# Row one-hot construction: slot distance on the Scalar engine and a single compare on the Vector engine

A Trainium2 kernel in raw Bass, reviewed for correctness before it was run.

## The reference

~~~python
import numpy as np
import jax
import jax.numpy as jnp
def _softmax(x, axis=-1):
    return jax.nn.softmax(x, axis=axis)
def _gelu(x):
    return jax.nn.gelu(x, approximate=True)
def _silu(x):
    return jax.nn.silu(x)
def _sigmoid(x):
    return jax.nn.sigmoid(x)
def _layernorm(x, axis=-1, eps=1e-05):
    m = jnp.mean(x, axis=axis, keepdims=True)
    v = jnp.var(x, axis=axis, keepdims=True)
    return (x - m) / jnp.sqrt(v + eps)
def _scatter_add(tgt, idx, src, axis=0):
    return tgt.at[idx].add(src)
def _segment_sum(src, seg, n):
    return jax.ops.segment_sum(src, seg, n)
kernel_name = 'mk_adj_resnorm_d2_adj_r2_8bcbf5'
def setup_inputs(seed: int=0):
    np.random.seed(seed)
    _w = jnp.asarray
    def _rec_inputs():
        import jax
        import jax.numpy as jnp
        _gk = jax.random.key(seed)
        x = -0.003407 + 1.001 * jax.random.normal(jax.random.fold_in(_gk, 1), (512, 128), jnp.float32)
        _w = (1.0 + jnp.arange(512, dtype=jnp.float32)) ** (-0.5)
        _w = _w / _w.mean()
        _pij = jnp.clip(0.00390625 * _w[:, None] * _w[None, :], 0.0, 1.0)
        _a = jax.random.uniform(jax.random.fold_in(_gk, 2), (512, 512)) < _pij
        adj = _a.astype(jnp.int32)
        return (x, adj)
    x, adj = _rec_inputs()
    def _L0_gnn_setup():
        import jax, jax.numpy as jnp
        import numpy as np
        N = 512
        H = 128
        key = jax.random.key(seed)
        k1, k2, k3, k4, k5, k6, k7 = jax.random.split(key, 7)
        s = 1.0 / np.sqrt(H)
        node_features = jax.random.normal(k1, (N, H), dtype=jnp.float32)
        adjacency_matrix = jax.random.randint(k2, (N, N), 0, 2, dtype=jnp.int32)
        edge_table = jax.random.normal(k3, (N * N, H), dtype=jnp.float32)
        w_ih = jax.random.uniform(k4, (3 * H, H), minval=-s, maxval=s, dtype=jnp.float32)
        w_hh = jax.random.uniform(k5, (3 * H, H), minval=-s, maxval=s, dtype=jnp.float32)
        b_ih = jax.random.uniform(k6, (3 * H,), minval=-s, maxval=s, dtype=jnp.float32)
        b_hh = jax.random.uniform(k7, (3 * H,), minval=-s, maxval=s, dtype=jnp.float32)
        return {'node_features': node_features, 'adjacency_matrix': adjacency_matrix, 'edge_table': edge_table, 'w_ih': w_ih, 'w_hh': w_hh, 'b_ih': b_ih, 'b_hh': b_hh}
    _L0_gnn_all = _L0_gnn_setup()
    _L0_gnn_in = {k: v for k, v in _L0_gnn_all.items() if k in ('edge_table', 'w_ih', 'w_hh', 'b_ih', 'b_hh')}
    del _L0_gnn_all
    def _L1_gnn_setup():
        import jax, jax.numpy as jnp
        import numpy as np
        NUM_NODES = 3072
        INPUT_DIM = 128
        OUTPUT_DIM = 128
        NUM_HEADS = 4
        HEAD_DIM = OUTPUT_DIM // NUM_HEADS
        NEG_INF = -9000000000000000.0
        key = jax.random.key(seed)
        k_x, k_adj, k_W, k_a = jax.random.split(key, 4)
        x = jax.random.normal(k_x, (NUM_NODES, INPUT_DIM), dtype=jnp.float32)
        adj = jax.random.randint(k_adj, (NUM_NODES, NUM_NODES), 0, 2, dtype=jnp.int32)
        W = jax.random.uniform(k_W, (NUM_HEADS, INPUT_DIM, HEAD_DIM), dtype=jnp.float32, minval=-1.0, maxval=1.0) * np.sqrt(6.0 / INPUT_DIM)
        a = jax.random.uniform(k_a, (NUM_HEADS, 2 * HEAD_DIM, 1), dtype=jnp.float32, minval=-1.0, maxval=1.0) * np.sqrt(6.0 / (2 * HEAD_DIM))
        return {'x': x, 'adj': adj, 'W': W, 'a': a}
    _L1_gnn_all = _L1_gnn_setup()
    _L1_gnn_in = {k: v for k, v in _L1_gnn_all.items() if k in ('W', 'a')}
    del _L1_gnn_all
    return {'x': x, 'adj': adj, 'L0_gnn_edge_table': _L0_gnn_in['edge_table'], 'L0_gnn_w_ih': _L0_gnn_in['w_ih'], 'L0_gnn_w_hh': _L0_gnn_in['w_hh'], 'L0_gnn_b_ih': _L0_gnn_in['b_ih'], 'L0_gnn_b_hh': _L0_gnn_in['b_hh'], 'L1_gnn_W': _L1_gnn_in['W'], 'L1_gnn_a': _L1_gnn_in['a']}
def reference(x, adj, L0_gnn_edge_table, L0_gnn_w_ih, L0_gnn_w_hh, L0_gnn_b_ih, L0_gnn_b_hh, L1_gnn_W, L1_gnn_a):
    import jax
    import jax.numpy as jnp
    def _L0_gnn_ref(node_features, adjacency_matrix, edge_table, w_ih, w_hh, b_ih, b_hh):
        import jax, jax.numpy as jnp
        import numpy as np
        N = 512
        H = 128
        n, h = node_features.shape
        T = edge_table.reshape(n, n, h)
        adj = adjacency_matrix.astype(node_features.dtype)
        agg = jnp.einsum('ij,jh,ijh->ih', adj, node_features, T)
        gi = agg @ w_ih.T + b_ih
        gh = node_features @ w_hh.T + b_hh
        ir, iz, in_ = jnp.split(gi, 3, axis=-1)
        hr, hz, hn = jnp.split(gh, 3, axis=-1)
        r = jax.nn.sigmoid(ir + hr)
        z = jax.nn.sigmoid(iz + hz)
        nn_ = jnp.tanh(in_ + r * hn)
        return (1.0 - z) * nn_ + z * node_features
    def _L1_gnn_ref(x, adj, W, a):
        import jax, jax.numpy as jnp
        import numpy as np
        NUM_NODES = 3072
        INPUT_DIM = 128
        OUTPUT_DIM = 128
        NUM_HEADS = 4
        HEAD_DIM = OUTPUT_DIM // NUM_HEADS
        NEG_INF = -9000000000000000.0
        H, Din, d = W.shape
        N = x.shape[0]
        h = jnp.einsum('ni,hid->hnd', x, W)
        a_dst = a[:, :d, 0]
        a_src = a[:, d:, 0]
        s_dst = jnp.einsum('hnd,hd->hn', h, a_dst)
        s_src = jnp.einsum('hnd,hd->hn', h, a_src)
        energy = jax.nn.leaky_relu(s_src[:, :, None] + s_dst[:, None, :], negative_slope=0.2)
        energy = jnp.where(adj[None] > 0, energy, NEG_INF)
        attention = jax.nn.softmax(energy, axis=-1)
        h_prime = jnp.einsum('hij,hjd->hid', attention, h)
        return jnp.reshape(h_prime, (N, H * d))
    x = _layernorm(x + _L0_gnn_ref(x, adj, L0_gnn_edge_table, L0_gnn_w_ih, L0_gnn_w_hh, L0_gnn_b_ih, L0_gnn_b_hh), axis=-1)
    x = _layernorm(x + _L1_gnn_ref(x, adj, L1_gnn_W, L1_gnn_a), axis=-1)
    return x
_drawn_inputs = setup_inputs
def setup_inputs(seed=0):
    import zlib
    import numpy as np
    out = dict(_drawn_inputs(seed))
    spreads = {}
    factors = {'L0_gnn_b_ih': 2.838, 'L0_gnn_b_hh': 4.706}
    for name, (base, spread) in spreads.items():
        noise = np.random.default_rng([zlib.crc32(name.encode()), seed]).standard_normal(out[name].shape)
        drawn = base * np.exp(spread * noise) if base else spread * noise
        out[name] = jnp.asarray(drawn.astype(out[name].dtype))
    for name, factor in factors.items():
        out[name] = (out[name] * factor).astype(out[name].dtype)
    return out
~~~

## The kernel before

This version passed the check below.

Parts that the change does not touch are left out, as marked.

~~~python
from contextlib import ExitStack
import concourse.bass as bass
from concourse import mybir
F32 = mybir.dt.float32
F16 = mybir.dt.float16
BF16 = mybir.dt.bfloat16
U32 = mybir.dt.uint32
I32 = mybir.dt.int32
ALU = mybir.AluOpType
ACT = mybir.ActivationFunctionType
P = 128
EPS = 1e-5
SLOPE = 0.2
NEG = -1e30
AX = mybir.AxisListType.X
CAP = 320
NC = 10
ORDER = (0, 1, 2, 3, 8, 4, 5, 6, 7, 9)
IDX = ((0,), (1,), (2, 3), (8,), (4, 5), (6, 7), (9,))
XGROUP = ((0, 1), (2, 3), (8,), (4, 5), (6, 7), (9,))
PAIRW = 2 * CAP + 64
def build_gnn(nc, x, x_turned, adj, adj_turned, edge_table, w_hh, w_ih, w_gat, w_gat_turned, columns, out):
    N, H = x.shape
    Q = N // P
    _, NH, D = w_gat.shape
    G = 4
    NBUF = 2
    NGROUP = N // G
    AHEAD = 2
    HV = H + NH
    assert H == P and NH * D == H and Q == 4
    with ExitStack() as ctx:
        def sb(name, shape, dt=F32):
            return ctx.enter_context(nc.sbuf_tensor(name, shape, dt))
        def ps(name, shape, dt=F32):
            return ctx.enter_context(nc.psum_tensor(name, shape, dt))
        def sem(name):
            return ctx.enter_context(nc.semaphore(name))
        x_parts = sb("x_parts", [P, 3, Q, H])
        x_il = x_parts[:, 0]
        x_flat = x_parts[:, 0:1].rearrange("p a q h -> p (a q h)")
        adj_i = sb("adj_i", [P, Q, N], I32)
        adj_t = sb("adj_t", [P, Q - 1, N], I32)
        wcat = sb("wcat", [P, H + 2 * NH])
        columns_sb = sb("columns_sb", [P, 8])
        a_col = columns_sb[:, 6:8]
        wcc = sb("wcc", [P, H + 2 * NH])
        bias_i = columns_sb[:, 0:3]
        bias_h = columns_sb[:, 3:6]
        bias_rz = sb("bias_rz", [P, 2])
        part128 = sb("part128", [P, P])
        ident = sb("ident", [P, P])
        ident16 = sb("ident16", [P, P], F16)
        upper16 = sb("upper16", [P, P], F16)
        upto16 = sb("upto16", [P, P], F16)
        step16 = sb("step16", [P, N], F16)
        headmask = sb("headmask", [P, NH])
        ones_f = sb("ones_f", [P, P])
        ones_adj = sb("ones_adj", [P, N], F16)
        slot_mid = sb("slot_mid", [P, CAP], F16)
        slot_mix = sb("slot_mix", [P, 2, 64], F16)
        slot0 = sb("slot0", [P, CAP], F16)
        jcol = sb("jcol", [P, Q], F16)
        icol = sb("icol", [P, 1], BF16)
        VS = 3 * P
        V0 = 64
        tile_off = sb("tile_off", [P, 2])
        row_w = sb("row_w", [P, Q * 20], F16)
        warm = sb("warm", [1, 8])
        prefix = sb("prefix", [P, N], F16)
        adj16 = sb("adj16", [P, N], F16)
        ones16 = sb("ones16", [P, 1], F16)
        adj_turn = sb("adj_turn", [P, Q - 1, N], F16)
        deg16 = sb("deg16", [P, Q], F16)
        tot_in = sb("tot_in", [P, 5, Q])
        margin = sb("margin", [P, 2, 3])
        totals = sb("totals", [P, 2 * Q])
        most = sb("most", [P, 1])
        both = sb("both", [P, 2])
        same = sb("same", [P, 1])
        flag = sb("flag", [P, 1], I32)
        held = sb("held", [P, 2, CAP], F16)
        rowhot = sb("rowhot", [P, 2 * PAIRW], F16)
        posm = sb("posm", [P, Q, N], F16)
        colhot = sb("colhot", [P, Q, Q * CAP], F16)
        eidx = sb("eidx", [P, NC], U32)
        edge = sb("edge", [P, NC, H])
        xr = sb("xr", [P, len(XGROUP), 4, P])
        eprod = sb("eprod", [P, NC, H])
        empty = sb("empty", [P, Q])
        empty16 = sb("empty16", [P, Q], F16)
        a_bd = sb("a_bd", [P, 2, NH])
        xT = sb("xT", [P, Q, P])
        whhT = sb("whhT", [P, 3, P])
        wT = sb("wT", [P, 4, P])
        aggT = sb("aggT", [P, Q, P])
        hn_sb = sb("hn_sb", [P, Q, P])
# ... lines 98 to 163 left out
        x_bank = [bank[4], bank[5]]
        base_bank = bank[6][:, 0:3]
        degree_bank = bank[4]
        rank_bank = bank[5]
# ... lines 168 to 173 left out
        def tile_at(t):
            return (t // 2) * PAIRW + (0, CAP + 64)[t % 2]
        def rows_of(t):
            return rowhot[:, tile_at(t):tile_at(t) + CAP]
        def rows_at(c):
            first = tile_at(c // 2) + (0, P, 64, P + 64)[c % 4]
# ... lines 180 to 186 left out
        def slots_of(c):
            if c < 8:
                first = (c // 4) * 2 * CAP + (0, 1, 3, 4)[c % 4] * P
            else:
                first = (c - 8) * 2 * CAP + 2 * P
            return slice(first, first + P)
        def cols_at(jb, c):
# ... lines 194 to 197 left out
        def group_of(c):
            return [c in cs for cs in XGROUP].index(True)
        def xg_at(c):
            k = group_of(c)
            return xr[:, k, XGROUP[k].index(c)]
        def rT_at(c, t):
            k = group_of(c)
            return xr[:, k, 2 + XGROUP[k].index(c) if c < 8 else 1 + t % 2]
        def hg_at(c):
            return (bank[0], bank[1], bank[7])[c // 4][:, (c % 4) * P:(c % 4 + 1) * P]
        s_x = sem("s_x"); s_adj = [sem(f"s_adj{q}") for q in range(Q)]; s_whh = sem("s_whh"); s_wih = sem("s_wih"); s_wg = sem("s_wg"); s_adjd = sem("s_adjd")
        s_cols = sem("s_cols"); s_one = sem("s_one")
        s_c0 = sem("s_c0"); s_cmask = sem("s_cmask"); s_cid = sem("s_cid"); s_ctri = sem("s_ctri"); s_slotc = sem("s_slotc")
        s_cidx = sem("s_cidx"); s_rw0 = sem("s_rw0"); s_rw = sem("s_rw"); s_head = sem("s_head"); s_tw = sem("s_tw")
        s_ones = sem("s_ones"); s_gap = sem("s_gap"); s_toff = sem("s_toff"); s_pad = sem("s_pad")
        s_scan = sem("s_scan"); s_base = sem("s_base"); s_basec = sem("s_basec"); s_held = sem("s_held"); s_bits = sem("s_bits"); s_deg = sem("s_deg")
        s_degp = sem("s_degp"); s_rank = sem("s_rank"); s_posT = sem("s_posT"); s_step = sem("s_step"); s_mid = sem("s_mid"); s_sum = sem("s_sum")
        s_pos = sem("s_pos"); s_row = sem("s_row"); s_sel = sem("s_sel"); s_col = sem("s_col")
        s_idxp = sem("s_idxp"); s_idx = sem("s_idx"); s_edge = [sem(f"s_edge{c}") for c in range(NC)]
        s_xres = sem("s_xres"); s_xlo = sem("s_xlo")
        s_xT = sem("s_xT")
        s_abd = sem("s_abd"); s_wap = sem("s_wap"); s_wa = sem("s_wa")
        s_sq = sem("s_sq"); s_totp = sem("s_totp"); s_flag = sem("s_flag"); s_emp = sem("s_emp"); s_emp16 = sem("s_emp16")
        s_rrp = sem("s_rrp"); s_rr = sem("s_rr"); s_new = sem("s_new")
        s_xg = sem("s_xg"); s_xgc = sem("s_xgc"); s_ep = sem("s_ep"); s_agg = sem("s_agg"); s_aggT = sem("s_aggT")
        s_gr = sem("s_gr"); s_gn = sem("s_gn"); s_gz = sem("s_gz"); s_tr = sem("s_tr"); s_tz = sem("s_tz")
        s_npre = sem("s_npre"); s_tn = sem("s_tn"); s_var = sem("s_var"); s_rstd = sem("s_rstd"); s_x1 = sem("s_x1"); s_yT = sem("s_yT"); s_yp = sem("s_yp"); s_hnp = sem("s_hnp"); s_hn = sem("s_hn"); s_brz = sem("s_brz")
        s_cmp = sem("s_cmp"); s_wcc = sem("s_wcc")
        s_x1Tp = sem("s_x1Tp"); s_x1T = sem("s_x1T"); s_proj = sem("s_proj"); s_u = sem("s_u"); s_u3 = sem("s_u3")
        s_h = sem("s_h"); s_hres = sem("s_hres"); s_hlo = sem("s_hlo")
        s_meanp = sem("s_meanp"); s_eps = sem("s_eps"); s_std = sem("s_std"); s_x1n = sem("s_x1n")
# ... lines 229 to 272 left out
        def _(pool):
            pool.wait_ge(s_c0, 4)
            nc.gpsimd.affine_select(out=upper16[:], in_=upper16[:], compare_op=ALU.is_ge, fill=1.0, base=0,
                                    pattern=[[-1, P]], channel_multiplier=1).then_inc(s_ctri, 1)
            nc.gpsimd.affine_select(out=ident16[:], in_=ident16[:], compare_op=ALU.not_equal, fill=1.0, base=0,
                                    pattern=[[-1, P]], channel_multiplier=1).then_inc(s_cid, 1)
            nc.gpsimd.affine_select(out=ident[:], in_=ident[:], compare_op=ALU.not_equal, fill=1.0, base=0,
                                    pattern=[[-1, P]], channel_multiplier=1).then_inc(s_cid, 1)
            nc.gpsimd.iota(slot0[:], [[1, CAP]], base=0, channel_multiplier=0,
                           allow_small_or_imprecise_dtypes=True).then_inc(s_slotc, 1)
            for hf in range(2):
                nc.gpsimd.iota(slot_mix[:, hf], [[1, 64]], base=(2 * P, 0)[hf], channel_multiplier=0,
                               allow_small_or_imprecise_dtypes=True).then_inc(s_slotc, 1)
            nc.gpsimd.iota(jcol[:], [[1, Q]], base=0, channel_multiplier=Q,
                           allow_small_or_imprecise_dtypes=True).then_inc(s_cidx, 1)
# ... lines 288 to 297 left out
            for e in range(len(IDX)):
                pool.wait_ge(s_idx, e + 1)
                for c in IDX[e]:
                    nc.gpsimd.indirect_dma_start(
                        out=edge[:, c], out_offset=None, in_=edge_table,
                        in_offset=bass.IndirectOffsetOnAxis(ap=eidx[:, c:c + 1], axis=0)).then_inc(s_edge[c], 16)
            pool.wait_ge(s_flag, 1)
# ... lines 305 to 315 left out
        def _(act):
            act.dma_start(columns_sb[:], columns).then_inc(s_cols, 16)
            act.wait_ge(s_pad, 1)
            nc.scalar.activation(warm[:, 1:2], warm[:, 0:1], ACT.Tanh)
            def bits(t):
                act.wait_ge(s_adj[t], 16)
                dst, src = (adj16[:], adj_i[:, 0]) if t == 0 else (adj_turn[:, t - 1], adj_t[:, t - 1])
                nc.scalar.activation(dst, src, ACT.Square, accum_out=tot_in[:, 3, t:t + 1]).then_inc(s_bits, 1)
            def keep_degree(t):
                if t > 0:
                    act.wait_ge(s_degp, t)
                    src = degree_bank[:, t:t + 1]
                else:
                    act.wait_ge(s_bits, Q)
                    src = tot_in[:, 3, 0:1]
                nc.scalar.copy(deg16[:, t:t + 1], src).then_inc(s_deg, 1)
            def positions(t):
                act.wait_ge(s_basec, t + 1)
                act.wait_ge(s_rank, t)
                nc.scalar.activation(posm[:, t], rank_bank, ACT.Identity, bias=tot_in[:, 1, t:t + 1]).then_inc(s_posT, 1)
            def sums(t):
                nc.scalar.activation(negm[:, t], adj_i[:, 0] if t == 0 else adj_t[:, t - 1], ACT.Copy, accum_out=tot_in[:, 4, t:t + 1]).then_inc(s_sum, 1)
            def keep_xr(k):
                act.wait_ge(s_xg, k + 1)
                n = 4 * P if len(XGROUP[k]) == 2 else 3 * P
                nc.scalar.copy(xr[:, k].rearrange("p f h -> p (f h)")[:, 0:n], x_bank[k % 2][:, 0:n]).then_inc(s_xgc, 1)
            bits(1)
            keep_degree(1)
            positions(1)
            bits(2)
            keep_degree(2)
            bits(3)
            positions(2)
            keep_degree(3)
            positions(3)
            bits(0)
            keep_degree(0)
            act.wait_ge(s_cols, 16)
            act.wait_ge(s_head, 1)
            nc.scalar.activation(a_bd[:, 0], headmask[:], ACT.Copy, scale=a_col[:, 0:1])
            nc.scalar.activation(a_bd[:, 1], headmask[:], ACT.Copy, scale=a_col[:, 1:2]).then_inc(s_abd, 1)
            sums(0)
            sums(1)
            act.wait_ge(s_hnp, 1)
            nc.scalar.activation(hn_sb[:].rearrange("h t p -> h (t p)"), bank[1], ACT.Identity, bias=bias_h[:, 2:3])\
                .then_inc(s_hn, 1)
            sums(2)
            sums(3)
            keep_xr(0)
            act.wait_ge(s_rrp, 1)
# ... lines 366 to 370 left out
            def gates(g):
                ts = slice(2 * g, 2 * g + 2)
                act.wait_ge(s_gr, g + 1)
                nc.scalar.activation(g_r[:, ts], r_ps[:, ts], ACT.Tanh, bias=bias_rz[:, 0:1], scale=0.5).then_inc(s_tr, 1)
                act.wait_ge(s_gz, g + 1)
                nc.scalar.activation(g_z[:, ts], z_ps[:, ts], ACT.Tanh, bias=bias_rz[:, 1:2], scale=0.5).then_inc(s_tz, 1)
                act.wait_ge(s_npre, g + 1)
                nc.scalar.activation(g_n[:, ts], g_n[:, ts], ACT.Tanh, bias=bias_i[:, 2:3]).then_inc(s_tn, 1)
            def deviation(k):
                ts = slice(2, 4) if k == 1 else slice(0, 4)
                act.wait_ge(s_eps, 2)
                act.wait_ge(s_var, k + 1)
                nc.scalar.activation(spread[:, ts], mv[:, ts, 1], ACT.Sqrt, bias=eps_col[:, k - 1:k]).then_inc(s_std, 1)
            def ready(func, k):
                nc.scalar.activation(warm[:, k:k + 1], warm[:, 0:1], func)
            def scaled_h(g, dst, done):
                act.wait_ge(s_proj, g + 1)
                act.wait_ge(s_u, g + 1)
                for i in range(2):
                    t = 2 * g + i
                    ins = nc.scalar.activation(dst[:, t], proj_bank[g][:, i, 0:H], ACT.Copy, scale=rstd[:, t:t + 1])
                ins.then_inc(done, 1)
            def keep_x1T():
# ... lines 394 to 421 left out
            with act.Else():
# ... lines 423 to 437 left out
                with act.Fori(0, Q) as t:
                    for n in range(NH):
                        act.wait_ge(s_e, t * NH + n + 1)
                        nc.scalar.activation(p_sb[:, n], e_sb[:, n], ACT.Exp, bias=nmax[:, n:n + 1],
                                             accum_out=rsum[:, n:n + 1]).then_inc(s_p, 1)
                deviation(2)
        @block.tensor
        def _(pe):
            def base(t):
                if t == 0:
                    pe.wait_ge(s_scan, 1)
                    deg = prefix[:, N - 1:N]
                else:
                    pe.wait_ge(s_deg, t)
                    pe.wait_ge(s_basec, t)
                    deg = deg16[:, t:t + 1]
                nc.tensor.matmul(base_bank[:, 0:2], upper16[:], deg.broadcast_to([P, 2]), start=True, stop=True)
                nc.tensor.matmul(base_bank[:, 2:3], upto16[:], deg, start=True, stop=True).then_inc(s_base, 1)
            def degrees(t):
                pe.wait_ge(s_one, 1)
                pe.wait_ge(s_bits, t)
                for k in range(Q):
                    mm = nc.tensor.matmul(degree_bank[:, t:t + 1], adj_turn[:, t - 1, k * P:(k + 1) * P], ones16[:],
                                          start=(k == 0), stop=(k == Q - 1))
                mm.then_inc(s_degp, 1)
            def ranks(t):
                pe.wait_ge(s_bits, t)
                if t > 1:
                    pe.wait_ge(s_posT, t - 1)
                for k in range(Q):
                    mm = nc.tensor.matmul(rank_bank[:, k * P:N], adj_turn[:, t - 1, k * P:(k + 1) * P], step16[:, 0:N - k * P],
                                          start=(k == 0), stop=(k == Q - 1), skip_group_check=True)
                mm.then_inc(s_rank, 1)
            def select(k):
# ... lines 472 to 475 left out
                for t in tiles:
                    if t == 0:
                        pe.wait_ge(s_pos, 1)
                    else:
                        pe.wait_ge(s_posT, t)
                    pe.wait_ge(s_row, t + 1)
                    for jb in range(Q):
                        if c < 8:
# ... lines 484 to 506 left out
            def source_rows(c):
# ... lines 508 to 511 left out
                if k == 0:
                    pe.wait_ge(s_deg, Q - 1)
                elif k == 1:
                    pe.wait_ge(s_posT, Q - 1)
# ... lines 516 to 521 left out
            def target_rows(k):
                cs = XGROUP[k]
                for i in range(2):
                    at = (len(cs) + i) * P
                    src = rows_at(cs[i]) if len(cs) == 2 else tail_rows(2 * (cs[0] - 8) + i)
                    mm = nc.tensor.matmul(x_bank[k % 2][:, at:at + P], src, ident16[:], start=True, stop=True)
                mm.then_inc(s_xg, 1)
            def source_features(k):
# ... lines 530 to 568 left out
            pe.wait_ge(s_cid, 2)
            pe.wait_ge(s_tw, 1)
            base(0)
            degrees(1)
# ... lines 573 to 610 left out
            for t in range(Q):
                first = 64 * (1 - t % 2)
                mm = nc.tensor.matmul(bank[7][0:16, first:first + CAP], row_w[:, 16 * t:16 * t + 16], rows_of(t),
                                      start=(t == 0), stop=(t == Q - 1), skip_group_check=True)
            mm.then_inc(s_rrp, 1)
# ... lines 616 to 618 left out
            nc.tensor.matmul(bank[3][:, 0:2 * NH], wT[:, 3], a_bd[:].rearrange("p k n -> p (k n)"),
                             start=True, stop=True).then_inc(s_wap, 1)
            pe.wait_ge(s_basec, Q)
            pe.wait_ge(s_bits, Q)
            pe.wait_ge(s_sum, Q)
            nc.tensor.matmul(bank[6][:, 0:2 * Q], ones_f[:], tot_in[:, 3:5].rearrange("p k t -> p (k t)"),
# ... lines 625 to 636 left out
            with pe.If(sparse == 1):
# ... lines 638 to 750 left out
                for t in range(Q):
                    nc.tensor.matmul(num_bank[t // 2][:, t % 2, H:HV], ident16[:], empty16[:, t:t + 1].broadcast_to([P, NH]),
                                     start=(t % 2 == 0), stop=False, skip_group_check=True)
                pe.wait_ge(s_vals, 1)
# ... lines 755 to 818 left out
        def _(dve):
            chain = [0]
            def link(ins):
                chain[0] += 1
                ins.then_inc(s_dv, 1)
                dve.wait_ge(s_dv, chain[0])
            nc.vector.memset(upper16[:], 0.0).then_inc(s_c0, 1)
            nc.vector.memset(ident16[:], 0.0).then_inc(s_c0, 1)
            nc.vector.memset(ident[:], 0.0).then_inc(s_c0, 1)
            nc.vector.memset(headmask[:], 1.0).then_inc(s_c0, 1)
            nc.vector.memset(warm[:], 0.0).then_inc(s_pad, 1)
            nc.vector.memset(row_w[:], 0.0).then_inc(s_rw0, 1)
            nc.vector.memset(ones16[:], 1.0).then_inc(s_one, 1)
            nc.vector.memset(ones_f[:], 1.0).then_inc(s_ones, 1)
            nc.vector.memset(ones_adj[:], 1.0).then_inc(s_ones, 1)
            nc.vector.memset(part128[:], 1.0 / P).then_inc(s_ones, 1)
            nc.vector.memset(step16[:, P:N], 1.0).then_inc(s_step, 1)
            nc.vector.memset(mhalf[:], -0.5)
            nc.vector.memset(part512[:], 1.0 / N)
            nc.vector.memset(eps_col[:, 0:1], 4 * EPS).then_inc(s_eps, 1)
            nc.vector.memset(eps_col[:, 1:2], EPS).then_inc(s_eps, 1)
            nc.vector.memset(margin[:, :, 0:1], -0.25)
            nc.vector.memset(margin[:, :, 2:3], -0.75)
            nc.vector.memset(margin[:, 0, 1:2], -0.5)
            nc.vector.memset(margin[:, 1, 1:2], 0.0)
            nc.vector.memset(rrow[:, 0:1], -1.0)
            nc.vector.memset(rrow[:, VS + 1:VS + 2], -1.0)
            for g in range(2):
                nc.vector.memset(rowhot[:, g * PAIRW + CAP:g * PAIRW + CAP + 64], 0.0).then_inc(s_gap, 1)
            for t in range(Q):
                part = slice(64 * (t % 2), 64 * (t % 2) + 64)
                nc.vector.memset(tile_off[part, t // 2:t // 2 + 1], float(N * t)).then_inc(s_toff, 1)
            dve.wait_ge(s_cid, 2)
            nc.vector.tensor_tensor(upto16[:], upper16[:], ident16[:], ALU.add).then_inc(s_tw, 1)
            dve.wait_ge(s_slotc, 3)
            nc.vector.tensor_scalar(slot_mid[:], slot0[:], 0.5, None, ALU.add).then_inc(s_mid, 1)
            nc.vector.tensor_scalar(slot_mix[:], slot_mix[:], 0.5, None, ALU.add).then_inc(s_mid, 1)
            nc.vector.scalar_tensor_tensor(step16[:, 0:P], ident16[:], 0.5, upper16[:], ALU.mult, ALU.add).then_inc(s_step, 1)
            dve.wait_ge(s_ones, 3)
            def keep_base(t):
                dve.wait_ge(s_base, t + 1)
                nc.vector.tensor_tensor(tot_in[:, 0:3, t], base_bank, margin[:, min(t, 1)], ALU.add).then_inc(s_basec, 1)
            def held_slots(t):
                dve.wait_ge(s_basec, t + 1)
                nc.vector.tensor_scalar(held[:, t % 2], slot0[:], tot_in[:, 0, t:t + 1], tot_in[:, 2, t:t + 1],
                                        ALU.max, ALU.min).then_inc(s_held, 1)
            def row_onehot(t):
                dve.wait_ge(s_held, t + 1)
                nc.vector.tensor_tensor(rows_of(t), held[:, t % 2], slot0[:], ALU.is_equal).then_inc(s_row, 1)
            def col_onehot(k):
                c = ORDER[k]
                dve.wait_ge(s_sel, k + 1)
                src = sel_bank[k % 2]
                if c < 8:
                    at = slots_of(c).start - (c // 2) * CAP
                    want = slot_mid[:, at:at + P]
                else:
                    want = slot_mix[:].rearrange("p a s -> p (a s)")
                nc.vector.tensor_tensor(colhot[:, :, slots_of(c)], src.rearrange("p (j s) -> p j s", j=Q),
                                        want.unsqueeze(1).broadcast_to([P, Q, P]), ALU.is_equal).then_inc(s_col, 1)
            def edge_index(e):
                dve.wait_ge(s_idxp, e + 1)
                c = IDX[e][0]
                n = len(IDX[e])
                off = float(N * (c // 2)) if c < 8 else tile_off[:, c - 8:c - 7]
                nc.vector.tensor_scalar(eidx[:, c:c + n], idx_bank[:, c:c + n], off, float(N * N - 1), ALU.add, ALU.min)\
                    .then_inc(s_idx, 1)
            def split_x(k):
                if k == 1:
                    dve.wait_ge(s_x, 16)
                    nc.vector.tensor_tensor(x_parts[:, 1], x_il, x3[:, 0], ALU.subtract).then_inc(s_xres, 1)
                else:
                    dve.wait_ge(s_xres, 1)
                    nc.vector.tensor_tensor(x_parts[:, 2], x_parts[:, 1], x3[:, 1], ALU.subtract).then_inc(s_xlo, 1)
            dve.wait_ge(s_adj[0], 16)
            nc.vector.tensor_tensor_scan(prefix[:], ones_adj[:], adj_i[:, 0], 0.0, ALU.mult, ALU.add).then_inc(s_scan, 1)
            keep_base(0)
            held_slots(0)
            dve.wait_ge(s_scan, 1)
            nc.vector.scalar_tensor_tensor(posm[:, 0], prefix[:], tot_in[:, 1, 0:1], adj_i[:, 0], ALU.add, ALU.mult)\
                .then_inc(s_pos, 1)
            row_onehot(0)
            keep_base(1)
            held_slots(1)
            dve.wait_ge(s_mid, 2)
            col_onehot(0)
            row_onehot(1)
            col_onehot(1)
            dve.wait_ge(s_toff, Q)
            edge_index(0)
            keep_base(2)
            held_slots(2)
            col_onehot(2)
            edge_index(1)
            row_onehot(2)
            split_x(1)
            col_onehot(3)
            col_onehot(4)
            keep_base(3)
            held_slots(3)
            edge_index(2)
            row_onehot(3)
            col_onehot(5)
            col_onehot(6)
            edge_index(3)
            split_x(2)
            col_onehot(7)
            edge_index(4)
            col_onehot(8)
            col_onehot(9)
            edge_index(5)
            edge_index(6)
            dve.wait_ge(s_cols, 16)
            link(nc.vector.tensor_tensor(bias_rz[:], bias_i[:, 0:2], bias_h[:, 0:2], ALU.add))
            nc.vector.tensor_scalar(bias_rz[:], bias_rz[:], 0.5, None, ALU.mult).then_inc(s_brz, 1)
            dve.wait_ge(s_totp, 1)
            link(nc.vector.tensor_copy(totals[:], bank[6][:, 0:2 * Q]))
            nc.vector.tensor_reduce(most[:], totals[:, 0:Q], AX, ALU.max)
            link(nc.vector.tensor_reduce(both[:], totals[:].rearrange("p (k t) -> p k t", k=2), AX, ALU.add))
            link(nc.vector.tensor_tensor(same[:], both[:, 0:1], both[:, 1:2], ALU.is_equal))
            nc.vector.scalar_tensor_tensor(flag[:], most[:], float(CAP), same[:], ALU.is_le, ALU.mult).then_inc(s_flag, 1)
            dve.wait_ge(s_deg, Q)
            nc.vector.tensor_scalar(empty[:], deg16[:], 0.0, None, ALU.is_equal).then_inc(s_emp, 1)
            dve.wait_ge(s_rr, 1)
            link(nc.vector.tensor_tensor(newrow[:], rrow[:, 1:VS + 2], rrow[:, 0:VS + 1], ALU.not_equal))
            nc.vector.tensor_scalar(newrow[:], newrow[:], NEG, None, ALU.mult).then_inc(s_new, 1)
            dve.wait_ge(s_cmp, 1)
            nc.vector.tensor_tensor(wcc[:], wcat[:], bank[3][:, 0:H + 2 * NH], ALU.subtract).then_inc(s_wcc, 1)
            def gated(g):
                ts = slice(2 * g, 2 * g + 2)
                dve.wait_ge(s_tr, g + 1)
                dve.wait_ge(s_hn, 1)
                link(nc.vector.scalar_tensor_tensor(g_t[:, ts], g_r[:, ts], 1.0, hn_sb[:, ts], ALU.add, ALU.mult))
                dve.wait_ge(s_gn, g + 1)
                nc.vector.scalar_tensor_tensor(g_n[:, ts], g_t[:, ts], 0.5, in_ps[:, ts], ALU.mult, ALU.add)\
                    .then_inc(s_npre, 1)
            def mixed(g, link):
                ts = slice(2 * g, 2 * g + 2)
                dve.wait_ge(s_tz, g + 1)
                nc.vector.scalar_tensor_tensor(g_t2[:, ts], g_z[:, ts], 3.0, xT[:, ts], ALU.add, ALU.mult)
                dve.wait_ge(s_tn, g + 1)
                link(nc.vector.scalar_tensor_tensor(g_t[:, ts], g_z[:, ts], 1.0, g_n[:, ts], ALU.subtract, ALU.mult))
                nc.vector.tensor_tensor(yT[:, ts], g_t2[:, ts], g_t[:, ts], ALU.subtract).then_inc(s_yT, 1)
            def invert(k):
                ts = slice(2, 4) if k == 1 else slice(0, 4)
                dve.wait_ge(s_std, k)
                nc.vector.reciprocal(rstd[:, ts], spread[:, ts]).then_inc(s_rstd, 1)
            def moments(g, link):
# ... lines 967 to 972 left out
                if g == 0:
                    link(ins)
                    nc.vector.tensor_scalar(epsv[:, 0:2], mv[:, 0:2, 1], 4 * EPS, None, ALU.add).then_inc(s_var, 1)
                else:
                    ins.then_inc(s_var, 1)
                    invert(1)
            def keep_u(g):
# ... lines 980 to 982 left out
                nc.vector.tensor_tensor(u_sb[:, ts], proj_bank[g][:, :, H:H + 2 * NH],
                                        rstd[:, ts].unsqueeze(2).broadcast_to([P, 2, 2 * NH]), ALU.mult).then_inc(s_u, 1)
            def normalise(g):
                for t in range(2 * g, 2 * g + 2):
                    nc.vector.tensor_scalar(x1[:, t], y_ps[:, t], mv[:, t, 0:1], rstd[:, t:t + 1], ALU.subtract, ALU.mult)\
                        .then_inc(s_x1, 1)
            def residual(ts, ns):
                return nc.vector.tensor_tensor(y2[:, ns].rearrange("p n (q d) -> p n q d", q=Q)[:, :, ts],
                                               x1n[:, ns].rearrange("p n (q d) -> p n q d", q=Q)[:, :, ts],
                                               hp[:, ts].rearrange("p q (n d) -> p n q d", n=NH)[:, ns], ALU.add)
            def final_stats(halves, ns):
                for n in range(ns.start, ns.stop):
# ... lines 995 to 997 left out
            def finish():
# ... lines 999 to 1003 left out
                for n in range(Q):
                    nc.vector.tensor_scalar(out_sb[:, n], y2[:, n], mv[:, n, 0:1], rstd[:, n:n + 1],
                                            ALU.subtract, ALU.mult).then_inc(s_o, 1)
            dve.wait_ge(s_flag, 1)
            sparse = dve.value_load(flag[0:1, 0:1], min_val=0, max_val=1)
            before = chain[0]
            with dve.If(sparse == 1):
                def product(k):
                    c = ORDER[k]
                    dve.wait_ge(s_xgc, group_of(c) + 1)
                    dve.wait_ge(s_edge[c], 16)
                    nc.vector.tensor_tensor(eprod[:, c], edge[:, c], xg_at(c), ALU.mult).then_inc(s_ep, 1)
                def split_u(g):
                    ts = slice(2 * g, 2 * g + 2)
                    dve.wait_ge(s_u, g + 1)
                    link(nc.vector.tensor_tensor(u_parts[:, ts, :, 1], u_sb[:, ts], u3[:, ts, :, 0], ALU.subtract))
                    nc.vector.tensor_tensor(u_parts[:, ts, :, 2], u_parts[:, ts, :, 1], u3[:, ts, :, 1], ALU.subtract)\
                        .then_inc(s_u3, 1)
                def split_h(g):
                    ts = slice(2 * g, 2 * g + 2)
                    dve.wait_ge(s_h, g + 1)
                    nc.vector.tensor_tensor(h_parts[:, 1, ts], h_parts[:, 0, ts], h3[:, 0, ts], ALU.subtract).then_inc(s_hres, 1)
                    dve.wait_ge(s_hres, g + 1)
                    nc.vector.tensor_tensor(h_parts[:, 2, ts], h_parts[:, 1, ts], h3[:, 1, ts], ALU.subtract).then_inc(s_hlo, 1)
                for k in range(5):
                    product(k)
# ... lines 1030 to 1048 left out
                link(nc.vector.tensor_reduce(z_sb[:], z_bank[:, 0:NC * 3 * NH].rearrange("p (c n k) -> p c n k", c=NC, n=NH),
                                             AX, ALU.add))
                link(nc.vector.scalar_tensor_tensor(z_all[:], z_sb[:].rearrange("p c n -> p (c n)"), SLOPE,
                                                    z_sb[:].rearrange("p c n -> p (c n)"), ALU.mult, ALU.max))
                shared = z_all[:, 8 * NH:NC * NH].rearrange("p (g n) -> p g n", g=2)
                nc.vector.tensor_copy(zs[:], shared.unsqueeze(2).broadcast_to([P, 2, 2, NH])).then_inc(s_zs, 1)
                normalise(1)
                dve.wait_ge(s_new, 1)
                dve.wait_ge(s_zT, 1)
                nc.vector.tensor_tensor_scan(zmax_f[:], newrow[:, 0:VS], zT_bank[:, V0:V0 + VS], 0.0, ALU.add, ALU.max)\
                    .then_inc(s_zf, 1)
                dve.wait_ge(s_zf, 1)
                nc.vector.tensor_tensor_scan(zmax[:, ::-1], newrow[:, VS:0:-1], zmax_f[:, ::-1], 0.0, ALU.add, ALU.max)\
                    .then_inc(s_zm, 1)
                dve.wait_ge(s_mT, 1)
                nc.vector.tensor_tensor(zd[:, 0:8].rearrange("p (t k) n -> p k t n", k=2),
                                        z_all[:, 0:8 * NH].rearrange("p (k t n) -> p k t n", k=2, t=Q),
                                        z_bank[:, 0:32].rearrange("p (k t n) -> p k t n", k=2, t=Q), ALU.subtract)
                nc.vector.tensor_tensor(zd[:, 8:NC].rearrange("p g n -> p (g n)"), z_all[:, 8 * NH:NC * NH], z_bank[:, 32:40],
                                        ALU.subtract).then_inc(s_zd, 1)
                dve.wait_ge(s_pe, 1)
                for b, cs in enumerate((slice(0, 4), slice(8, 10), slice(4, 8))):
                    dve.wait_ge(s_hg, b + 1)
                    n = cs.stop - cs.start
                    nc.vector.tensor_tensor(vals[:, cs, 0:H].rearrange("p c (n d) -> p c n d", n=NH),
                                            (bank[0], bank[7], bank[1])[b][:, 0:n * P]
                                            .rearrange("p (c n d) -> p c n d", c=n, n=NH),
                                            vals[:, cs, H:HV].unsqueeze(3).broadcast_to([P, n, NH, D]), ALU.mult)\
                        .then_inc(s_vals, 1)
                def reciprocals(k):
                    dve.wait_ge(s_num, k + 1)
                    return nc.vector.reciprocal(dinv[:, 2 * k:2 * k + 2], num_bank[k][:, :, H:HV])
                def divide(k, ns):
                    heads = ns.stop - ns.start
                    return nc.vector.tensor_tensor(hp[:, 2 * k:2 * k + 2].rearrange("p q (n d) -> p q n d", n=NH)[:, :, ns],
                                                   num_bank[k][:, :, 0:H].rearrange("p q (n d) -> p q n d", n=NH)[:, :, ns],
                                                   dinv[:, 2 * k:2 * k + 2, ns].unsqueeze(3).broadcast_to([P, 2, heads, D]),
                                                   ALU.mult)
                dve.wait_ge(s_x1n, 16 * Q)
# ... lines 1088 to 1102 left out
            with dve.Else():
# ... lines 1104 to 1106 left out
                dve.wait_ge(s_wa, 1)
                nc.vector.tensor_copy(wa_wide[:], wcat[:, H:H + NH].unsqueeze(2).broadcast_to([P, NH, P])).then_inc(s_wide, 1)
                nc.vector.tensor_scalar(negm.rearrange("p q (j s) -> p q j s", j=Q),
                                        adj_i[:].rearrange("p q (s j) -> p q j s", j=Q), 0.0, NEG, ALU.is_le, ALU.mult)\
                    .then_inc(s_neg, 1)
                with dve.Fori(0, NGROUP // NBUF) as it:
                    for b in range(NBUF):
                        dve.wait_ge(s_T[b], it * 16 + 16)
                        dve.wait_ge(s_dagg, it * NBUF + AHEAD)
                        xb = x_flat.unsqueeze(1).broadcast_to([P, G, Q * H])
                        nc.vector.tensor_tensor(prod[:, b % 2], T_buf[:, b], xb, ALU.mult).then_inc(s_prod, 1)
                for g in range(2):
                    gated(g)
# ... lines 1120 to 1160 left out
def kernel(**inputs):
# ... lines 1162 to 1168 left out
    N, H = x.shape
    Q = N // P
    NH, _, D = w_gat.shape
# ... lines 1172 to 1187 left out
    for name in laid:
        a = _np.ascontiguousarray(laid[name])
        arrays[f"in_{name}"] = a
        args.append(nc.dram_tensor(f"in_{name}", a.shape, _mybir.dt.from_np(a.dtype), kind="ExternalInput").ap())
    out = nc.dram_tensor("out_0", x.shape, F32, kind="ExternalOutput").ap()
# ... lines 1193 to 1196 left out
~~~

## The change

The change shortens the Vector engine's part in building the row one-hots. A row owns slot s when |2s + 1 - 2B - deg| < deg, where B is its exclusive prefix of degrees. TensorE therefore produces -(2B + deg), B and deg through `around16`, `upper16` and `ident16`. ScalarE then takes the absolute value in `slots_away`, and VectorE is left with one `is_lt` against a per-partition scalar in place of a clamp and an equality test.

~~~diff
--- before.py
+++ after.py
@@ -51,9 +51,9 @@
         part128 = sb("part128", [P, P])
         ident = sb("ident", [P, P])
         ident16 = sb("ident16", [P, P], F16)
         upper16 = sb("upper16", [P, P], F16)
-        upto16 = sb("upto16", [P, P], F16)
+        around16 = sb("around16", [P, P], F16)
         step16 = sb("step16", [P, N], F16)
         headmask = sb("headmask", [P, NH])
         ones_f = sb("ones_f", [P, P])
         ones_adj = sb("ones_adj", [P, N], F16)
@@ -78,9 +78,9 @@
         most = sb("most", [P, 1])
         both = sb("both", [P, 2])
         same = sb("same", [P, 1])
         flag = sb("flag", [P, 1], I32)
-        held = sb("held", [P, 2, CAP], F16)
+        away = sb("away", [P, 2, CAP], F16)
         rowhot = sb("rowhot", [P, 2 * PAIRW], F16)
         posm = sb("posm", [P, Q, N], F16)
         colhot = sb("colhot", [P, Q, Q * CAP], F16)
         eidx = sb("eidx", [P, NC], U32)
@@ -209,9 +209,9 @@
         s_cols = sem("s_cols"); s_one = sem("s_one")
         s_c0 = sem("s_c0"); s_cmask = sem("s_cmask"); s_cid = sem("s_cid"); s_ctri = sem("s_ctri"); s_slotc = sem("s_slotc")
         s_cidx = sem("s_cidx"); s_rw0 = sem("s_rw0"); s_rw = sem("s_rw"); s_head = sem("s_head"); s_tw = sem("s_tw")
         s_ones = sem("s_ones"); s_gap = sem("s_gap"); s_toff = sem("s_toff"); s_pad = sem("s_pad")
-        s_scan = sem("s_scan"); s_base = sem("s_base"); s_basec = sem("s_basec"); s_held = sem("s_held"); s_bits = sem("s_bits"); s_deg = sem("s_deg")
+        s_scan = sem("s_scan"); s_base = sem("s_base"); s_basec = sem("s_basec"); s_away = sem("s_away"); s_bits = sem("s_bits"); s_deg = sem("s_deg")
         s_degp = sem("s_degp"); s_rank = sem("s_rank"); s_posT = sem("s_posT"); s_step = sem("s_step"); s_mid = sem("s_mid"); s_sum = sem("s_sum")
         s_pos = sem("s_pos"); s_row = sem("s_row"); s_sel = sem("s_sel"); s_col = sem("s_col")
         s_idxp = sem("s_idxp"); s_idx = sem("s_idx"); s_edge = [sem(f"s_edge{c}") for c in range(NC)]
         s_xres = sem("s_xres"); s_xlo = sem("s_xlo")
@@ -328,8 +328,14 @@
                 else:
                     act.wait_ge(s_bits, Q)
                     src = tot_in[:, 3, 0:1]
                 nc.scalar.copy(deg16[:, t:t + 1], src).then_inc(s_deg, 1)
+            def slots_away(t):
+                act.wait_ge(s_basec, t + 1)
+                act.wait_ge(s_slotc, 1)
+                if t >= 2:
+                    act.wait_ge(s_row, t - 1)
+                nc.scalar.activation(away[:, t % 2], slot0[:], ACT.Abs, bias=tot_in[:, 0, t:t + 1], scale=2.0).then_inc(s_away, 1)
             def positions(t):
                 act.wait_ge(s_basec, t + 1)
                 act.wait_ge(s_rank, t)
                 nc.scalar.activation(posm[:, t], rank_bank, ACT.Identity, bias=tot_in[:, 1, t:t + 1]).then_inc(s_posT, 1)
@@ -339,15 +345,19 @@
                 act.wait_ge(s_xg, k + 1)
                 n = 4 * P if len(XGROUP[k]) == 2 else 3 * P
                 nc.scalar.copy(xr[:, k].rearrange("p f h -> p (f h)")[:, 0:n], x_bank[k % 2][:, 0:n]).then_inc(s_xgc, 1)
             bits(1)
+            slots_away(0)
             keep_degree(1)
+            slots_away(1)
             positions(1)
             bits(2)
             keep_degree(2)
             bits(3)
+            slots_away(2)
             positions(2)
             keep_degree(3)
+            slots_away(3)
             positions(3)
             bits(0)
             keep_degree(0)
             act.wait_ge(s_cols, 16)
@@ -450,10 +460,11 @@
                 else:
                     pe.wait_ge(s_deg, t)
                     pe.wait_ge(s_basec, t)
                     deg = deg16[:, t:t + 1]
-                nc.tensor.matmul(base_bank[:, 0:2], upper16[:], deg.broadcast_to([P, 2]), start=True, stop=True)
-                nc.tensor.matmul(base_bank[:, 2:3], upto16[:], deg, start=True, stop=True).then_inc(s_base, 1)
+                nc.tensor.matmul(base_bank[:, 0:1], around16[:], deg, start=True, stop=True)
+                nc.tensor.matmul(base_bank[:, 1:2], upper16[:], deg, start=True, stop=True)
+                nc.tensor.matmul(base_bank[:, 2:3], ident16[:], deg, start=True, stop=True).then_inc(s_base, 1)
             def degrees(t):
                 pe.wait_ge(s_one, 1)
                 pe.wait_ge(s_bits, t)
                 for k in range(Q):
@@ -836,10 +847,10 @@
             nc.vector.memset(mhalf[:], -0.5)
             nc.vector.memset(part512[:], 1.0 / N)
             nc.vector.memset(eps_col[:, 0:1], 4 * EPS).then_inc(s_eps, 1)
             nc.vector.memset(eps_col[:, 1:2], EPS).then_inc(s_eps, 1)
-            nc.vector.memset(margin[:, :, 0:1], -0.25)
-            nc.vector.memset(margin[:, :, 2:3], -0.75)
+            nc.vector.memset(margin[:, :, 0:1], 1.0)
+            nc.vector.memset(margin[:, :, 2:3], 0.0)
             nc.vector.memset(margin[:, 0, 1:2], -0.5)
             nc.vector.memset(margin[:, 1, 1:2], 0.0)
             nc.vector.memset(rrow[:, 0:1], -1.0)
             nc.vector.memset(rrow[:, VS + 1:VS + 2], -1.0)
@@ -848,24 +859,20 @@
             for t in range(Q):
                 part = slice(64 * (t % 2), 64 * (t % 2) + 64)
                 nc.vector.memset(tile_off[part, t // 2:t // 2 + 1], float(N * t)).then_inc(s_toff, 1)
             dve.wait_ge(s_cid, 2)
-            nc.vector.tensor_tensor(upto16[:], upper16[:], ident16[:], ALU.add).then_inc(s_tw, 1)
+            nc.vector.scalar_tensor_tensor(around16[:], upper16[:], -2.0, ident16[:], ALU.mult, ALU.subtract).then_inc(s_tw, 1)
             dve.wait_ge(s_slotc, 3)
             nc.vector.tensor_scalar(slot_mid[:], slot0[:], 0.5, None, ALU.add).then_inc(s_mid, 1)
             nc.vector.tensor_scalar(slot_mix[:], slot_mix[:], 0.5, None, ALU.add).then_inc(s_mid, 1)
             nc.vector.scalar_tensor_tensor(step16[:, 0:P], ident16[:], 0.5, upper16[:], ALU.mult, ALU.add).then_inc(s_step, 1)
             dve.wait_ge(s_ones, 3)
             def keep_base(t):
                 dve.wait_ge(s_base, t + 1)
                 nc.vector.tensor_tensor(tot_in[:, 0:3, t], base_bank, margin[:, min(t, 1)], ALU.add).then_inc(s_basec, 1)
-            def held_slots(t):
-                dve.wait_ge(s_basec, t + 1)
-                nc.vector.tensor_scalar(held[:, t % 2], slot0[:], tot_in[:, 0, t:t + 1], tot_in[:, 2, t:t + 1],
-                                        ALU.max, ALU.min).then_inc(s_held, 1)
             def row_onehot(t):
-                dve.wait_ge(s_held, t + 1)
-                nc.vector.tensor_tensor(rows_of(t), held[:, t % 2], slot0[:], ALU.is_equal).then_inc(s_row, 1)
+                dve.wait_ge(s_away, t + 1)
+                nc.vector.tensor_scalar(rows_of(t), away[:, t % 2], tot_in[:, 2, t:t + 1], None, ALU.is_lt).then_inc(s_row, 1)
             def col_onehot(k):
                 c = ORDER[k]
                 dve.wait_ge(s_sel, k + 1)
                 src = sel_bank[k % 2]
@@ -892,31 +899,27 @@
                     nc.vector.tensor_tensor(x_parts[:, 2], x_parts[:, 1], x3[:, 1], ALU.subtract).then_inc(s_xlo, 1)
             dve.wait_ge(s_adj[0], 16)
             nc.vector.tensor_tensor_scan(prefix[:], ones_adj[:], adj_i[:, 0], 0.0, ALU.mult, ALU.add).then_inc(s_scan, 1)
             keep_base(0)
-            held_slots(0)
             dve.wait_ge(s_scan, 1)
             nc.vector.scalar_tensor_tensor(posm[:, 0], prefix[:], tot_in[:, 1, 0:1], adj_i[:, 0], ALU.add, ALU.mult)\
                 .then_inc(s_pos, 1)
             row_onehot(0)
             keep_base(1)
-            held_slots(1)
             dve.wait_ge(s_mid, 2)
             col_onehot(0)
             row_onehot(1)
             col_onehot(1)
             dve.wait_ge(s_toff, Q)
             edge_index(0)
             keep_base(2)
-            held_slots(2)
             col_onehot(2)
             edge_index(1)
             row_onehot(2)
             split_x(1)
             col_onehot(3)
             col_onehot(4)
             keep_base(3)
-            held_slots(3)
             edge_index(2)
             row_onehot(3)
             col_onehot(5)
             col_onehot(6)
~~~

## The check

The check is the build for the chip, then a run in the instruction-level simulator with its race detector on. The run must end, and the outputs must be finite and agree with the reference within bounds. The ways it can end:

A. it passes
B. a data race: two accesses to the same memory (SBUF, PSUM or DRAM) that nothing orders, a PSUM bank conflict among them
C. a semaphore race: a wait that different increments can meet, or an increment or clear that is not ordered with a wait and can change what the wait sees
D. deadlock or hang: instructions wait on each other for ever, whether the build finds the cycle, the simulator stops, or the run times out
E. NaN or inf turns up in an output or on the way
F. wrong values: finite, but they differ from the reference by more than the check allows
G. a read of memory that was never written or still holds another tile's data, or an access out of bounds
H. the build refuses the kernel: no space, an operand or instruction that the hardware rules do not allow, or a check of the builder such as low-precision accumulation
I. the chip stops the program with an error

## The review, before the run

**Least trusted place: VectorE order around `keep_base(0)`.** The old sequence was `keep_base(0)`, `held_slots(0)`, `dve.wait_ge(s_scan, 1)`, then the `posm[:, 0]` instruction.
- `held_slots` opened with `dve.wait_ge(s_basec, t + 1)`. That was VectorE's only wait on its own `keep_base` result.
- The new sequence is `keep_base(0)`, `dve.wait_ge(s_scan, 1)`, then `scalar_tensor_tensor(posm[:, 0], prefix[:], tot_in[:, 1, 0:1], ...)`.
- `keep_base(0)` writes `tot_in[:, 0:3, 0]`, and the next Vector instruction reads `tot_in[:, 1, 0:1]` as its pointer scalar.
- `s_scan` reached 1 before `keep_base(0)` could start, because `base(0)` on PE waits for it. That wait therefore orders nothing after the write.
- The first wait that covers the write is `s_away >= 1` in `row_onehot(0)`, one instruction too late.

The Trainium skill's Vector engine page says program order and the DRAIN do not make a same-engine read-after-write safe. Its measured case is a [P,1] result read stale as the next op's scalar operand. The rest of the kernel respects this: `link` waits on `s_dv`, `split_x(2)` waits on `s_xres`, and the scan into `zmax` waits on `s_zf`. A race detector should report this pair on `tot_in`.

**Other readers of `tot_in`.**
- `slots_away(t)` and `positions(t)` on ACT both wait for `s_basec >= t + 1`.
- `row_onehot(t)` reads `tot_in[:, 2, t]` after `s_away >= t + 1`. ACT raises that only after `s_basec >= t + 1`, so the chain DVE to ACT to DVE covers it.
- `posm[:, 1..3]` is made on ACT. Only tile 0 has the gap.

**`away` double buffer.** `slots_away(2)` waits for `s_row >= 1` and `slots_away(3)` for `s_row >= 2`. These are the one-hots of tiles 0 and 1, which read the same halves. Safe.

**Semaphore counts.** `s_away` gets four increments, all from ACT in tile order, against waits of 1 to 4. `s_slotc >= 1` is met by the `slot0` iota, which is Pool's first of three increments. Nothing shown clears either.

**Deadlock.**
- `slots_away(0)` needs `s_basec` 1, which needs `base(0)` and the scan. Neither depends on ACT.
- `slots_away(1..3)` each stand directly before `positions(t)`, which already waits for the same `s_basec` value.
- VectorE reaches `row_onehot(3)` after `keep_base(3)`. That implies `s_deg` 3, so ACT has passed `keep_degree(3)` and can run `slots_away(3)`. No cycle.

**PSUM.** Three matmuls write columns 0, 1 and 2 of `base_bank`, each with start and stop. None accumulates, so clearing the written bits of the bank costs nothing. `base(t)` waits for `s_basec >= t` before overwriting, and `keep_base` waits for `s_base`, raised by the last matmul. Safe.

**Constants.** `around16` is ordered by `s_tw`, and `ident16` and `upper16` by `s_cid`. The `margin` memsets precede the `s_tw` instruction on VectorE, so `s_base` covers them.

**Numerics.** `around16` = -2·upper - ident, so column 0 plus 1.0 is 1 - 2B - deg.
- For s from B to B + deg - 1 the distance is at most deg - 1. At either neighbour it is deg + 1.
- With B = 5, deg = 3, slots 4 to 8 give 4, 2, 0, 2, 4, and only 5, 6 and 7 pass `< 3`.
- deg = 0 gives an odd distance of at least 1, never below 0.
- On the sparse path the integers stay below 2048, exact in fp16. Larger ones belong to the dense path.
- Column 1 keeps its margins of -0.5 and 0.

**Build.** `away` and `around16` replace buffers of equal size, and `s_away` replaces `s_held`. The ScalarE page lists abs in every table set. The operand forms match existing calls.

Chances: A 7%, B 85%, C 2%, D 1%, E 1%, F 2%, G 1%, H 1%, I 0%.

Forecast: B

## The result

The version failed with a data race.

~~~text
RaceCondition: Single-core race (core 0)
READ(tot_in) without proper synchronization with prior op WRITE(tot_in) which is DVE instruction #33, but this READ is only synchronized with DVE instructions through #32.
Prior Instruction I-1340 : DVE TensorTensor wait:S[s_base]>=1 out=[dt.float32@tot_in_set:[[20, 128], [4, 3]]] in=[dt.float32@bank6_set:[[512, 128], [1, 3]], dt.float32@margin_set:[[6, 128], [1, 3]]] op=AluOpType.add  update:S[s_basec]++1
Current Instruction I-1342 : DVE TensorScalarPtr wait:S[s_scan]>=1 out=[dt.float16@posm_set:[[2048, 128], [1, 512]]] in=[dt.float16@prefix_set:[[512, 128], [1, 512]], dt.float32@tot_in_set+4:[[20, 128], [1, 1]], dt.int32@adj_i_set:[[2048, 128], [1, 512]]] op0=AluOpType.add reverse0=False op1=AluOpType.mult reverse1=False apply_transpose=False is_tensor_scalar_addr=False is_scalar_tensor_tensor=True is_tensor_tensor_scan=False negate_second_output=False  update:S[s_pos]++1
~~~

## The repair

A later version passed the same check. Against the failing version:

~~~diff
--- before.py
+++ after.py
@@ -895,18 +895,19 @@
                     dve.wait_ge(s_x, 16)
                     nc.vector.tensor_tensor(x_parts[:, 1], x_il, x3[:, 0], ALU.subtract).then_inc(s_xres, 1)
                 else:
                     dve.wait_ge(s_xres, 1)
                     nc.vector.tensor_tensor(x_parts[:, 2], x_parts[:, 1], x3[:, 1], ALU.subtract).then_inc(s_xlo, 1)
             dve.wait_ge(s_adj[0], 16)
             nc.vector.tensor_tensor_scan(prefix[:], ones_adj[:], adj_i[:, 0], 0.0, ALU.mult, ALU.add).then_inc(s_scan, 1)
             keep_base(0)
             dve.wait_ge(s_scan, 1)
+            dve.wait_ge(s_basec, 1)
             nc.vector.scalar_tensor_tensor(posm[:, 0], prefix[:], tot_in[:, 1, 0:1], adj_i[:, 0], ALU.add, ALU.mult)\
                 .then_inc(s_pos, 1)
             row_onehot(0)
             keep_base(1)
             dve.wait_ge(s_mid, 2)
             col_onehot(0)
             row_onehot(1)
             col_onehot(1)
             dve.wait_ge(s_toff, Q)
~~~

## Why

**The fault.** The change deletes `held_slots(0)`, which stood between two Vector instructions and opened with `dve.wait_ge(s_basec, t + 1)`. The code that remains is:

- `keep_base(0)`, which writes `tot_in[:, 0:3, t]` for t = 0 and raises `s_basec`;
- `dve.wait_ge(s_scan, 1)`;
- the `scalar_tensor_tensor` into `posm[:, 0]`, which takes `tot_in[:, 1, 0:1]` as its per-partition scalar.

No wait on the completion of `keep_base(0)` is left before the read.

**The overlap.** `tot_in` is `[P, 5, Q]`, that is 20 floats per partition. The write pattern in the message is `[4, 3]` from the start of the row, so it covers elements 0, 4 and 8. The read is printed as `tot_in_set+4`, element 4. That element holds the prefix of degrees plus its margin, which `posm[:, 0]` adds.

**Why the message says #33 and #32.** Counting the Vector block from its first line:

- the memsets are 1 to 27;
- `around16` is 28;
- the two `s_mid` instructions are 29 and 30;
- the first block of `step16` is 31;
- the scan into `prefix` is 32;
- `keep_base(0)` is 33.

The reader's own wait is `S[s_scan]>=1`, and the scan raises that semaphore. It therefore proves the Vector engine done through 32 and says nothing of 33.

The wait cannot help by chance either. `base(0)` on PE waits for `s_scan`, and `keep_base(0)` waits for PE's `s_base`, so `s_scan` is already 1 before instruction 33 starts.

**Why it passed before.** The old `held_slots(0)` waited for `s_basec >= 1` for its own sake. The `posm[:, 0]` instruction behind it in the same queue was covered by that wait without naming it. The wait left with the function. The replacement wait, `dve.wait_ge(s_away, t + 1)` in `row_onehot(0)`, reaches back to `keep_base(0)` through ACT's `slots_away(0)`, but it stands after the `posm[:, 0]` instruction.

For tiles 1 to 3 the removal costs nothing. The Vector engine's read of `tot_in[:, 2, t]` follows `s_away >= t + 1`, and their `posm` is written on ACT after `act.wait_ge(s_basec, t + 1)`.

**The repair.** It adds one line, `dve.wait_ge(s_basec, 1)`, directly before the `posm[:, 0]` instruction. `keep_base(0)` is the only instruction that can have raised `s_basec` there, since `keep_base(1)` is issued later on the same engine. The wait can therefore be met only by the completion of the write in question.

This is a cure: it puts a real order between writer and reader. It adds no cycle, because `keep_base(0)` stands earlier in the queue and waits for PE's `s_base`, and the waits shown before `base(0)` on PE (`s_cid`, `s_tw`, `s_scan`) need nothing later in the Vector queue.

The diff holds no other change. The new matmuls, the margins, `slots_away`, the `away` double buffer and the `is_lt` compare stay as they were. The later version passes with them, so they had no part in the failure.

**What is not settled.** The message reports an ordering fault, not a value. No run shows what `posm[:, 0]` would have held if the run had gone on.

## On a chip

Harm on a chip is likely. The Trainium skill's Vector engine page reports that, with no semaphore between two consecutive Vector instructions, a `[P,1]` result used as the next one's per-partition scalar was read stale in every trial; tile 0's slot positions would then be built on old contents of `tot_in`. That measurement was under the default ordering mode with `tensor_reduce` as the writer; here the writer is a `tensor_tensor`, the already met `s_scan` wait stands between the two, and no run of this kernel on a chip is shown.

## The review in hindsight

The review was right, and the message names the same pair of instructions. The deciding step was to ask what the deleted `held_slots(0)` had ordered besides its own operands: "That was VectorE's only wait on its own `keep_base` result."

It then tested the wait that was left instead of accepting its presence: "`s_scan` reached 1 before `keep_base(0)` could start, because `base(0)` on PE waits for it." That closed the one easy escape, and the message's "only synchronized with DVE instructions through #32" says the same thing.

It also limited the gap to tile 0, and the one-line repair bears that out. The arithmetic, semaphore counts, PSUM and deadlock points it closed as safe are consistent with the later version passing with that code unchanged.

## What to carry to other kernels

When a change removes or moves an instruction together with its waits, list every later instruction which relied on those waits, on that engine or through its semaphores on another, not only the one that carried them. For each reader on the same engine as its writer, off TensorE, find an explicit drain between the two, or a wait that can be met only after the writer has completed, directly or through another engine, and that stands before the read; program order does not count. A wait that is met by an instruction standing before the writer, as the wait on `s_scan` is here, does not show that the writer has finished.
